# A change to a kernel

A Trainium2 kernel in raw Bass. Each change is traced through the code before it is run; then its result is given, and at the end why.

## The inputs

From the reference program:

~~~python
kernel_name = 'mk_cond_resid_d4_seqx_r4_e9d981'
~~~

The reference program's inputs, by name, type and shape:

~~~text
x: float32 [8, 256, 512]
cond_2048: float32 [8, 512]
L0_cond_b: float32 [512]
L1_cond_coupling: float32 [512, 512]
L1_cond_bias: float32 [512]
L2_cond_Wq: float32 [16, 256, 16]
L2_cond_Wk: float32 [16, 256, 16]
L2_cond_Wv: float32 [16, 256, 16]
L2_cond_Wo: float32 [256, 256]
L3_cond_W_emb: float32 [512, 1024]
L3_cond_b_emb: float32 [1024]
L3_cond_g_norm: float32 [512]
L3_cond_W_qkv: float32 [512, 1536]
L3_cond_g_q: float32 [32]
L3_cond_g_k: float32 [32]
L3_cond_W_out: float32 [512, 512]
~~~

## The kernel

This version passes the check below. Parts that the changes do not touch are left out, as marked.

~~~python
from contextlib import ExitStack
import concourse.bass as bass
from concourse import mybir
F32 = mybir.dt.float32
F16 = mybir.dt.float16
I32 = mybir.dt.int32
ALU = mybir.AluOpType
ACT = mybir.ActivationFunctionType
AX = mybir.AxisListType
RMAX = bass.bass_isa.ReduceOp.max
P = 128
DT = 0.01
H = DT / 2
# ... lines 14 to 18 left out
    def __init__(self, sem, per, base=0):
        self.sem, self.per, self.base, self.n = sem, per, base, 0
    def by(self, ins):
        self.n += 1
        ins.then_inc(self.sem, 1)
        return self.n
    def wait(self, eng, turn, n):
        eng.wait_ge(self.sem, turn * self.per + (self.base + n))
def build(nc, x, cond, L0_b, coupling, L1_bias, Wq, Wk, Wv, Wo, W_emb, b_emb, g_norm, W_qkv, g_q, g_k,
          W_out, out):
    B, T, D = x.shape
    TAPS = cond.shape[0]
    C = D // P
    TC = T // P
    CB = C * B
    HEADS, DK = Wq.shape[0], Wq.shape[2]
# ... lines 35 to 38 left out
    SCALE3 = float(DH) ** -0.5
    assert (B, C, TC, TAPS, DK, DH) == (8, 4, 2, 8, 16, 32)
    with ExitStack() as ctx:
        def sb(name, shape, dt=F32):
            return ctx.enter_context(nc.sbuf_tensor(name, shape, dt))
        def sem(name):
            return ctx.enter_context(nc.semaphore(name))
        padded = sb("padded_x", [P, (T + TAPS - 1) * CB])
        drive = sb("drive", [P, T, CB])
        trace = sb("trace", [P, (T + 1) * CB])
        c_hi = sb("c_hi", [P, C, D], F16)
        c_lo = sb("c_lo", [P, C, D], F16)
        wqkv = sb("wqkv", [P, C, 3 * D])
# ... lines 52 to 60 stand in the diff
        rows = sb("rows", [16, D])
        cols = sb("cols", [P, C, 16])
        taps = sb("taps", [P, TAPS, CB])
        conv_bias = sb("conv_bias", [P, CB])
        h_sigma = sb("h_sigma", [P, CB])
        neg_bias = sb("neg_bias", [P, C])
        cmax = sb("cmax", [P, 2])
        cmaxb = sb("bias_sum", [P, C])
        ebits = sb("ebits", [P, 2], I32)
        pow2 = sb("pow2", [P, 2])
        cs = sb("consts", [P, 10])
# ... lines 72 to 99 left out
        wo2 = sb("wo2", [P, 2, T])
        fold = sb("fold", [P, DK])
        wo_sum = sb("wo_sum", [DK, T])
        params = sb("params", [P, B, 12])
# ... lines 104 to 106 left out
        k2t = sb("k2t", [P, D])
        v2 = sb("v2", [P, C, DK + 1])
        negmax2 = sb("negmax2", [P, C])
        e2 = sb("e2", [P, C, D])
        rden2 = sb("rden2", [P, C])
        rmask2 = sb("rmask2", [P, C])
        head2 = sb("head2", [P, C, DK])
        head2t = sb("head2t", [DK, D])
        ss3 = sb("ss3", [P, TC])
        ms3 = sb("ms3", [P, TC])
        r3 = sb("r3", [P, TC])
        xnt = sb("xnt", [P, C, T])
        sqs = [sb(f"sq_{i}", [P, D]) for i in range(2)]
        hss = sb("head_ss", [P, 4, NH])
        hms = sb("head_ms", [P, 4, NH])
# ... lines 122 to 127 stand in the diff
        kt = sb("kt", [P, C, T])
        v3h = sb("v3_hi", [P, TC, D], F16)
        v3l = sb("v3_lo", [P, TC, D], F16)
        vmax = sb("v_bound_parts", [P, 4])
        wvmax = sb("wv_max", [P, C])
        vbits = sb("v_exponent", [P, 2], I32)
        vscale = sb("v_scale", [P, 2])
        negmax3 = sb("negmax3", [P, 2, TC])
        e3 = [sb(f"e3_{i}", [P, TC, T]) for i in range(2)]
        e3t_hi = [sb(f"e3t_hi_{i}", [P, TC, T], F16) for i in range(2)]
        e3t_lo = [sb(f"e3t_lo_{i}", [P, TC, T], F16) for i in range(2)]
# ... lines 139 to 141 left out
        bank = [ctx.enter_context(nc.psum_tensor(f"bank{i}", [P, 512], F32)) for i in range(5)]
# ... lines 143 to 148 left out
        s_ld = sem("weights_loaded")
# ... lines 150 to 155 left out
        s_cols = sem("cols_ready")
        s_cm = sem("coupling_max")
        s_cma = sem("coupling_max_all")
        s_ct = sem("coupling_transposed")
        s_cte = sem("coupling_evacuated")
# ... lines 161 to 167 stand in the diff
        s_wos = sem("wo_products")
        s_xl = [sem(f"x_loaded{j}") for j in range(4)]
        s_xt = sem("x_transposed")
        s_xe = [sem(f"x_evacuated{j}") for j in range(2)]
        s_pad = sem("pad_cleared")
        s_drv = sem("drive_ready")
# ... lines 174 to 187 left out
        s_tr = sem("trace_done")
        s_vm = sem("v_bound_parts_ready")
        s_vs = sem("v_scale_ready")
        s_vma = sem("v_bound_parts_all")
# ... lines 192 to 194 left out
        def signal(name, per):
            return Signal(sem(name), per, 1)
        def tail_signals():
# ... lines 198 to 204 stand in the diff
                pv=signal("l2_pv", 1), h2=signal("l2_head", 3), h2t=signal("l2_head_t", 1),
                h2e=signal("l2_head_t_ready", 1), o2=signal("l2_out", 2), x3=signal("x3_ready", 2),
                ss=signal("x3_squares", 2), ms=signal("x3_mean", 1), r3=signal("x3_rms", 1),
                x3n=signal("x3_normed", 2), xnp=signal("xn_transposed", 2), xnt=signal("xnt_ready", 4),
                keep=signal("x3_kept", 1),
                qkv=signal("l3_qkv", 6), sqr=signal("qk_squares", 4), hs=signal("qk_sums", 4),
                hm3=signal("qk_means", 4), hr=signal("qk_rms", 4), qkn=signal("qk_normed", 4),
                v3=signal("v3_hi_ready", 2), v3l=signal("v3_lo_ready", 2), qkp=signal("qk_transposed", 4), qkt=signal("qkt_ready", 6), qkt2=signal("qkt_ready_too", 4),
                s3=signal("l3_scores", NH), m3=signal("l3_max", NH), e3=signal("l3_exp", NH),
                et=signal("l3_probs_t", NH), eth=signal("l3_probs_t_hi", NH), etl=signal("l3_probs_t_lo", NH), pv3=signal("l3_pv", NH),
                rd=signal("l3_rden", 2), on=signal("l3_o_ready", 2), ot=signal("l3_o_t", 2),
                ote=signal("l3_o_t_ready", 2), op=signal("l3_out", 2), rs=signal("res_part", 2),
                res=signal("res_ready", 2), stored=signal("stored", 32))
        S = tail_signals()
# ... lines 219 to 225 stand in the diff
            sp.dma_start(rows[0:B, :], cond).then_inc(s_lr, 16)
            for r, v in ((8, one(L0_b)), (9, one(L1_bias)), (10, one(g_norm)), (11, one(b_emb[0:D])),
                         (12, one(b_emb[D:2 * D])), (15, one(L0_b))):
                sp.dma_start(rows[r:r + 1, :], v).then_inc(s_lr, 16)
            for r, v in ((13, g_q), (14, g_k)):
                sp.dma_start(rows[r:r + 1, :].rearrange("o (h d) -> o h d", d=DH),
# ... lines 232 to 241 stand in the diff
            sp.dma_start(wv2[:], Wv[1].rearrange("(c p) k -> p c k", p=P)).then_inc(s_ld, 16)
# ... lines 243 to 248 stand in the diff
                sp.dma_start(hmask[:], row.to_broadcast([DK, D])).then_inc(S["hm"].sem, 16)
                sp.dma_start(k2t[32:33, :], row).then_inc(S["hm"].sem, 16)
            def store(b):
                for tc in range(TC):
                    S["res"].wait(sp, b, tc + 1)
                    sp.dma_start(out[bass.ds(b, 1), tc * P:(tc + 1) * P, :].rearrange("o t d -> (o t) d"),
                                 res[:, tc]).then_inc(S["stored"].sem, 16)
            masks(0)
            with sp.Fori(0, B - 1) as b:
# ... lines 258 to 260 left out
            sp.wait_ge(S["stored"].sem, 32 * B + 1)
        @block.gpsimd
        def _(pool):
# ... lines 264 to 266 left out
            g.affine_select(out=ident[:], in_=ident[:], compare_op=ALU.not_equal, fill=1.0, base=0,
                            pattern=[[-1, P]], channel_multiplier=1).then_inc(s_id, 1)
            g.memset(wqk2[:], 0.0).then_inc(s_rowz, 1)
# ... lines 270 to 275 stand in the diff
            pool.wait_ge(s_pool, 2)
            g.memset(q2t[32:33, :], 1.0)
            g.memset(k2t[64:65, :], 1.0).then_inc(s_pool, 1)
# ... lines 279 to 281 left out
            pool.wait_ge(s_par, 1)
            pool.wait_ge(s_pool, 3)
            pool.wait_ge(s_pad, 1)
            for e in s_xe:
                pool.wait_ge(e, B + 1)
            ch = Signal(s_pool, 6, 3)
            with pool.Fori(0, T) as t:
                ch.wait(pool, t, 0)
                win = padded[:, bass.ds(t * CB, TAPS * CB)]
                g.tensor_tensor(prod[:], win, taps[:].rearrange("p k c -> p (k c)"), ALU.mult).then_inc(s_pool, 1)
                g.tensor_tensor(xb[:], padded[:, bass.ds(t * CB + (TAPS - 1) * CB, CB)], conv_bias[:],
                                ALU.add).then_inc(s_pool, 1)
                ch.wait(pool, t, 2)
                g.tensor_tensor(half[:], prod[:, 0:4 * CB], prod[:, 4 * CB:8 * CB], ALU.add).then_inc(s_pool, 1)
                ch.wait(pool, t, 3)
                g.tensor_tensor(quart[:], half[:, 0:2 * CB], half[:, 2 * CB:4 * CB], ALU.add).then_inc(s_pool, 1)
                ch.wait(pool, t, 4)
                g.tensor_tensor(conv[:], quart[:, 0:CB], quart[:, CB:2 * CB], ALU.add).then_inc(s_pool, 1)
                ch.wait(pool, t, 5)
                g.tensor_tensor(dsum[:], conv[:], xb[:], ALU.add).then_inc(s_pool, 1)
# ... lines 302 to 307 stand in the diff
                g.partition_all_reduce(vmax[:, 2 + i:3 + i], vmax[:, i:i + 1], P, RMAX).then_inc(s_vma, 1)
            def batch_params(f):
                S["xnt"].wait(pool, f, 0)
                S["h2"].wait(pool, f, 0)
                S["par"].by(g.tensor_copy(par[:], params[:, bass.ds(f, 1), :].rearrange("p o c -> p (o c)")))
            def x3_rms(f):
                S["ms"].wait(pool, f, 1)
                S["r3"].by(g.tensor_tensor(r3[:], ms3[:], halves[:, 0:TC], ALU.pow))
            def back(b):
                S["x3"].wait(pool, b, 2)
                S["rs"].wait(pool, b, 0)
                S["keep"].by(g.tensor_tensor(x3k, x3, ones[:].unsqueeze(2).to_broadcast([P, TC, D]), ALU.mult))
                for i in range(4):
                    S["hm3"].wait(pool, b, i + 1)
                    S["hr"].by(g.tensor_tensor(hr[:, i], hms[:, i], halves[:], ALU.pow))
# ... lines 323 to 328 stand in the diff
            back(B - 1)
        @block.scalar
        def _(act):
# ... lines 332 to 343 stand in the diff
            for j in range(3):
                reg = act.alloc_register(f"tanh_scale{j}")
                act.reg_load(reg, cs[0:1, j:j + 1].bitcast(I32))
                scale.append(reg)
            with act.Fori(0, T) as t:
                step = act.snap(t + 1)
                for k in range(4):
                    src, s = ((q3, scale[2]), (Z[1][:, 0:CB], scale[0]), (Z[2][:, 0:CB], scale[0]),
                              (q4h[:], scale[1]))[k]
                    for x in range(2):
                        act.wait_ge(s_q[k][x], step)
                        a.activation(tanh_hl[:, CH * x:CH * (x + 1), 0:B], r8(src)[:, CH * x:CH * (x + 1)], ACT.Tanh,
                                     scale=s).then_inc(s_hi[k][x], 1)
                        a.activation(tanh_f[:, HALF * x:HALF * (x + 1)], src[:, HALF * x:HALF * (x + 1)], ACT.Tanh,
                                     scale=s).then_inc(s_tf[k][x], 1)
                    if k == 0:
                        act.wait_ge(s_clip, step)
                        a.activation(qsq[:], Z[0][:, 0:CB], ACT.Square, scale=scale[0]).then_inc(s_sq[0], 1)
                        a.activation(trace[:, bass.ds(t * CB, CB)], Z[0][:, 0:CB], ACT.Copy)
                    else:
                        a.activation(qsq[:], src, ACT.Square, scale=s).then_inc(s_sq[k], 1)
# ... lines 365 to 371 stand in the diff
                S["x2"].by(a.copy(x2[:, 0], bank[6][:]))
            def queries_values(f):
                S["proj"].wait(act, f, 1)
                S["st"].wait(act, f, 0)
                S["qkv2"].by(a.activation(q2t[0:DK, :], bank[6][0:DK, :], ACT.Copy, scale=SCALE2))
                S["proj"].wait(act, f, 2)
                S["pv"].wait(act, f, 0)
                S["qkv2"].by(a.copy(v2[:, :, 0:DK], bank[7][:, 0:C * DK].rearrange("p (c k) -> p c k", c=C)))
# ... lines 380 to 394 left out
            def normed_turned(f, b):
                S["par"].wait(act, f, 1)
                if b is not None:
                    S["qkv"].wait(act, b, 6)
                for dc in range(C):
                    if dc % 2 == 0:
                        S["xnp"].wait(act, f, dc // 2 + 1)
                    S["xnt"].by(a.activation(xnt[:, dc], bank[6 + dc // 2][:, (dc % 2) * T:(dc % 2 + 1) * T],
# ... lines 403 to 433 stand in the diff
                        S["et"].wait(act, b, h - 1)
                    for tc in range(TC):
                        e = a.activation(e3[h % 2][:, tc], bank[h % 2][:, tc * T:(tc + 1) * T], ACT.Exp,
# ... lines 437 to 441 left out
                for h in range(NH):
# ... lines 443 to 449 left out
                    if f is not None:
# ... lines 451 to 458 left out
                if f is not None:
                    normed_turned(f, b)
                for tc in range(TC):
                    S["ot"].wait(act, b, tc + 1)
# ... lines 463 to 468 stand in the diff
            head_turned(0)
            x3_squares(0)
# ... lines 471 to 475 left out
        def _(pe):
            mm = nc.tensor.matmul
# ... lines 478 to 483 left out
            with pe.Fori(0, B // 2) as i:
                for j in range(4):
                    pe.wait_ge(s_xl[j], i * 16 + 16)
                    pe.wait_ge(s_xe[j % 2], i * 2 + (j // 2 + 1))
                    for c in range(C):
                        ins = tr(bank[j][:, c * P:(c + 1) * P], xl[j][:, c * P:(c + 1) * P], ident[:])
                    ins.then_inc(s_xt, 1)
            pe.wait_ge(s_lc, 16)
            for mc in range(C):
                pe.wait_ge(s_xe[mc % 2], B + 1)
# ... lines 494 to 510 stand in the diff
                for k in range(4):
                    def lows(x, y):
                        for kc in range(CH * x, CH * (x + 1)):
                            for m in range(CH):
                                mm(ps_prod[y][:, y, m * B:(m + 1) * B],
                                   c_lo[:, kc, (CH * y + m) * P:(CH * y + m + 1) * P], tanh_hl[:, kc, 0:B],
                                   start=(kc == 0 and m == 0), stop=False, skip_group_check=True)
                    def highs(x, y):
                        for m in range(CH):
                            for kc in range(CH * x, CH * (x + 1)):
                                both = tanh_hl[:, kc, :].rearrange("p (s b) -> p s b", s=2)
                                ins = mm(ps_prod[y][:, :, m * B:(m + 1) * B],
                                         c_hi[:, kc, (CH * y + m) * P:(CH * y + m + 1) * P], both,
# ... lines 524 to 536 left out
                    lows(1, 1)
                    highs(1, 1).then_inc(s_mm[k][1], 1)
# ... lines 539 to 545 stand in the diff
                    S["xtr"].by(ins)
            def projections(f):
                S["x2"].wait(pe, f, 2)
                for tc in range(TC):
                    ins = mm(bank[6][:], wqk2[:, tc], x2[:, tc], start=(tc == 0), stop=(tc == TC - 1))
                S["proj"].by(ins)
                for c in range(C):
                    for tc in range(TC):
                        ins = mm(bank[7][:, c * DK:(c + 1) * DK], x2[:, tc, c * P:(c + 1) * P], wv2[:, tc],
                                 start=(tc == 0), stop=(tc == TC - 1))
                S["proj"].by(ins)
            def query_scores(f, n):
                if n == 0:
                    S["qkv2"].wait(pe, f, 2)
                    S["kk"].wait(pe, f, 1)
                    S["hm_done"].wait(pe, f, 2)
                for qc in (2 * n, 2 * n + 1):
                    if qc >= 2:
                        S["mx"].wait(pe, f, qc - 1)
                    S["sc"].by(mm(bank[6 + qc % 2][:], q2t[0:64, qc * P:(qc + 1) * P], k2t[0:64, :], start=True,
                                  stop=True))
# ... lines 567 to 595 left out
            def normed_turns(f):
                for dc in range(C):
                    for tc in range(TC):
                        S["x3n"].wait(pe, f, tc + 1)
                        ins = tr(bank[6 + dc // 2][:, (dc % 2) * T + tc * P:(dc % 2) * T + (tc + 1) * P],
# ... lines 601 to 603 left out
            def back(b, f):
                def qkv(m):
                    tc, j = m // 3, m % 3
                    for dc in range(C):
                        ins = mm(bank[m][:], xnt[:, dc, tc * P:(tc + 1) * P], wqkv[:, dc, j * D:(j + 1) * D],
                                 start=(dc == 0), stop=(dc == C - 1))
# ... lines 610 to 617 stand in the diff
                    S["qkp"].by(ins)
                S["ote"].wait(pe, b, 0)
                S["res"].wait(pe, b, 0)
                S["xnt"].wait(pe, b, 4)
                qkv(0)
# ... lines 623 to 642 stand in the diff
                    c = h // HPC
                    if h >= 2:
                        S["e3"].wait(pe, b, h - 1)
                    for tc in range(TC):
                        ins = mm(bank[h % 2][:, tc * T:(tc + 1) * T], qth[h % HPC][:, c, tc * P:(tc + 1) * P],
                                 kt[:, c, :], start=True, stop=True)
                    S["s3"].by(ins)
                def turn(h):
# ... lines 651 to 654 left out
                    for kc in range(TC):
                        for tc in range(TC):
                            ins = tr(bank[2 + h % 2][:, kc * T + tc * P:kc * T + (tc + 1) * P],
                                     e3[h % 2][:, tc, kc * P:(kc + 1) * P], ident[:])
                    S["et"].by(ins)
                def pv(h):
                    S["etl"].wait(pe, b, h + 1)
                    for tc in range(TC):
                        for n, (kc, e, vv) in enumerate((kc, e, vv) for e, vv in
                                                        ((e3t_lo, v3h), (e3t_hi, v3l), (e3t_hi, v3h))
                                                        for kc in range(TC)):
# ... lines 666 to 674 stand in the diff
                    if h >= 2:
                        pv(h - 2)
                    turn(h)
                    if f is not None:
# ... lines 679 to 692 left out
                for dc in range(C):
                    for tc in range(TC):
                        S["on"].wait(pe, b, tc + 1)
                        ins = tr(bank[dc // 2][:, (dc % 2) * T + tc * P:(dc % 2) * T + (tc + 1) * P],
# ... lines 697 to 700 left out
                for tc in range(TC):
                    for dc in range(C):
                        ins = mm(bank[2 + tc][:], o_t[:, dc, tc * P:(tc + 1) * P], wout[:, dc], start=(dc == 0),
                                 stop=(dc == C - 1))
# ... lines 705 to 710 stand in the diff
            key_scores(0, 0)
            key_scores(0, 1)
# ... lines 713 to 720 left out
        def _(dve):
            v = nc.vector
            STT = v.scalar_tensor_tensor
            chain = [0]
            def link(ins):
                chain[0] += 1
                ins.then_inc(s_vec0, 1)
                dve.wait_ge(s_vec0, chain[0])
            dve.wait_ge(s_lc, 16)
            v.tensor_reduce(cmax[:, 0:1], coup.rearrange("p c m -> p (c m)"), AX.X, ALU.max,
                            apply_absolute_value=True).then_inc(s_cm, 1)
            dve.wait_ge(s_colp, 1)
            v.tensor_copy(cols[:].rearrange("p c r -> p (c r)"), bank[4][:, 0:64]).then_inc(s_cols, 1)
            dve.wait_ge(s_cols, 1)
# ... lines 735 to 749 left out
            link(v.tensor_scalar(neg_bias[:], cols[:, :, 9], -1.0, SHIFT, ALU.mult, ALU.add))
            link(v.tensor_tensor(cmaxb[:], cols[:, :, 8], neg_bias[:], ALU.subtract))
            v.tensor_copy(r8(conv_bias[:]), cmaxb[:].unsqueeze(2).to_broadcast([P, C, B]))
            v.tensor_copy(h_sigma[:], cs[:, 3:4].to_broadcast([P, CB])).then_inc(s_par, 1)
            v.memset(upper[:], BIG)
            v.memset(lower[:], -BIG)
            link(v.tensor_scalar(r8(Z[0][:, 0:CB]), cols[:, :, 0:B], pow2[:, 1:2], None, ALU.mult))
            v.tensor_scalar(q3, Z[0][:, 0:CB], 3.0, None, ALU.mult)
            link(v.tensor_scalar(p3, Z[0][:, 0:CB], cs[:, 8:9], None, ALU.add))
            link(v.tensor_scalar(p3, p3, 3.0, None, ALU.mult))
            link(v.tensor_reduce(of_head[:], ident[:].rearrange("p (r j) -> p r j", j=DH), AX.X, ALU.add))
            link(v.tensor_scalar(gains[:, HPC:HPC + 1], cols[:, 0, 14:15], SCALE3, None, ALU.mult))
            link(v.tensor_scalar(gains[:, 0:HPC], of_head[:], cols[:, 0, 13:14], None, ALU.mult))
# ... lines 763 to 797 stand in the diff
            dve.wait_ge(s_const, 1)
            for x in range(2):
                v.tensor_copy(yv[:, x:x + 1], q3[:, x:x + 1]).then_inc(s_q[0][x], 1)
            def reduced(k, x, step):
# ... lines 802 to 804 left out
                v.tensor_reduce((Z[1], Z[2], q4h, sum3)[k][:, HALF * x:HALF * (x + 1)],
                                ps_half[x].rearrange("p s c -> p c s"), AX.X,
                                ALU.add).then_inc(s_q[(k + 1) % 4][x], 1)
            def clip_above(step):
                dve.wait_ge(s_q[0][0], step)
                dve.wait_ge(s_q[0][1], step)
                STT(unclipped[:], sum3[:], 1.0 / 3.0, upper[:], ALU.mult, ALU.min).then_inc(s_up, 1)
# ... lines 812 to 814 left out
            def low_part(k, x, step):
                dve.wait_ge(s_tf[k][x], step)
                c = slice(CH * x, CH * (x + 1))
                v.tensor_tensor(tanh_hl[:, c, B:2 * B], r8(tanh_f[:])[:, c], tanh_hl[:, c, 0:B],
                                ALU.subtract).then_inc(s_lo[k][x], 1)
            def addend(k, step, dr):
                q, p = Z[k][:, 0:CB], Z[k][:, CB:2 * CB]
                if k == 0:
# ... lines 823 to 827 left out
                    dve.wait_ge(s_drv, step)
                    v.tensor_tensor(q_hd[:], dr, q, ALU.add).then_inc(s_hd[0], 1)
                if k in (1, 2):
                    dve.wait_ge(s_q[k][0], step)
                    dve.wait_ge(s_q[k][1], step)
                    STT(yv[:], p, -BETA, q, ALU.mult, ALU.add).then_inc(s_y[k], 1)
                    low_part(k, 0, step)
                    if k == 1:
                        v.tensor_tensor(acc[:], Z[1][:], Z[0][:], ALU.subtract).then_inc(s_acc[1], 1)
                    else:
                        dve.wait_ge(s_acc[1], step)
                        STT(acc[:], Z[2][:], 2.0, acc[:], ALU.mult, ALU.add).then_inc(s_acc[2], 1)
                    low_part(k, 1, step)
                if k == 3:
# ... lines 842 to 844 left out
                    STT(acc_hd[:], q4h[:], 2.0, acc_d[:], ALU.mult, ALU.add).then_inc(s_hd[3], 1)
                    low_part(3, 0, step)
                    STT(acc[:, CB:2 * CB], p, 1.0 - H * EPSILON * BETA, acc[:, CB:2 * CB], ALU.mult,
                        ALU.add).then_inc(s_accp, 1)
# ... lines 849 to 855 left out
                STT(wv_[:], p, -H, (q_hd, q_hd, q_hd2, acc_hd)[k][:], ALU.mult, ALU.add).then_inc(s_w[k], 1)
                if k == 0:
                    STT(yv[:], p, -BETA, q, ALU.mult, ALU.add).then_inc(s_y[0], 1)
                if k in (1, 2):
                    dve.wait_ge(s_y[k], step)
                    STT(Z[k + 1][:, CB:2 * CB], yv[:], (1, 1, 2)[k] * H * EPSILON, Z[0][:, CB:2 * CB],
                        ALU.mult, ALU.add).then_inc(s_p[k + 1], 1)
# ... lines 863 to 866 left out
                STT(psC[:, 2:4, 0:HALF], cub[:].rearrange("p (x c) -> p x c", x=2), -(1, 1, 1, 2)[k] * H / 3,
                    wv_[:].rearrange("p (x c) -> p x c", x=2), ALU.mult, ALU.add).then_inc(s_b[k], 1)
                if k == 0:
                    dve.wait_ge(s_y[0], step)
                    STT(Z[1][:, CB:2 * CB], yv[:], H * EPSILON, Z[0][:, CB:2 * CB], ALU.mult,
                        ALU.add).then_inc(s_p[1], 1)
            def stages(step, dr):
                for k in range(3):
                    addend(k, step, dr)
                    reduced(k, 0, step)
                    if k == 0:
                        STT(q_hd2[:], Z[0][:, 0:CB], 0.5, dr, ALU.mult, ALU.add).then_inc(s_hd2, 1)
                    if k == 2:
                        dve.wait_ge(s_acc[2], step)
                        v.tensor_tensor(acc_d[:], dr, acc[:, 0:CB], ALU.add).then_inc(s_accd, 1)
# ... lines 882 to 884 left out
            for t_, (q_bound, p_bound) in ((upper, (cs[:, 4:5], cs[:, 6:7])), (lower, (cs[:, 5:6], cs[:, 7:8]))):
                link(v.tensor_copy(t_[:, 0:CB], q_bound.to_broadcast([P, CB])))
                link(v.tensor_copy(t_[:, CB:2 * CB], p_bound.to_broadcast([P, CB])))
            STEPS = 3
            assert (T - 1) % STEPS == 0
            with dve.Fori(0, (T - 1) // STEPS) as turn:
                first = dve.snap(turn * STEPS)
                step = dve.snap(first + 1)
                for i in range(STEPS):
# ... lines 894 to 896 left out
                    stages(step, drive[:, bass.ds(first + (i + 1), 1), :].rearrange("p o c -> p (o c)"))
            reduced(3, 0, T)
# ... lines 899 to 928 stand in the diff
            def keys(f):
                S["proj"].wait(dve, f, 1)
                S["qkv2"].wait(dve, f, 1)
                S["hm"].wait(dve, f, 32)
                S["kk"].by(v.tensor_tensor(k2t[0:DK, :], bank[6][32:32 + DK, :], hmask[:], ALU.mult))
            def query_maxima(f, n):
                for qc in (2 * n, 2 * n + 1):
                    S["sc"].wait(dve, f, qc + 1)
                    S["mx"].by(v.tensor_reduce(negmax2[:, qc:qc + 1], bank[6 + qc % 2][:], AX.X, ALU.max, negate=True))
# ... lines 938 to 952 left out
            def x3_mean(f):
                S["ss"].wait(dve, f, 2)
                S["ms"].by(v.tensor_scalar(ms3[:], ss3[:], 1.0 / D, RMS_EPS, ALU.mult, ALU.add))
            def x3_normed(f):
                S["r3"].wait(dve, f, 1)
                S["xnp"].wait(dve, f, 0)
                for tc in range(TC):
                    S["x3n"].by(v.tensor_scalar(x3n[:, tc], x3[:, tc], r3[:, tc:tc + 1], None, ALU.mult))
            def back(b, f):
                def head_queries(tc):
                    S["qkt"].wait(dve, b, 3 * tc + 2)
                    for r in (2, 3):
# ... lines 965 to 975 stand in the diff
                    S["qkn"].by(v.tensor_tensor(qkn[i % 2][:].rearrange("p (h d) -> p h d", d=DH),
                                                bank[i // 2 * 3 + i % 2][:].rearrange("p (h d) -> p h d", d=DH),
                                                hr[:, i].unsqueeze(2).to_broadcast([P, NH, DH]), ALU.mult))
                def values_low(tc):
# ... lines 980 to 1002 stand in the diff
                                               AX.X, ALU.max, negate=True))
                maxima(0)
                maxima(1)
                for h in range(NH):
# ... lines 1007 to 1011 left out
                    S["etl"].by(v.tensor_tensor(e3t_lo[h % 2][:].rearrange("p k t -> p (k t)"), bank[2 + h % 2][:],
                                                e3t_hi[h % 2][:].rearrange("p k t -> p (k t)"), ALU.subtract))
                    if f is not None:
# ... lines 1015 to 1028 left out
                for tc in range(TC):
                    S["on"].by(v.tensor_tensor(o_sb[:, tc].rearrange("p (h d) -> p h d", d=DH),
                                               bank[4 + tc][:].rearrange("p (h d) -> p h d", d=DH),
                                               rden3[:, tc].unsqueeze(2).to_broadcast([P, NH, DH]), ALU.mult))
# ... lines 1033 to 1035 left out
                for tc in range(TC):
                    S["rs"].by(v.tensor_tensor(res[:, tc], o_sb[:, tc], x3k[:, tc], ALU.add))
                for tc in range(TC):
# ... lines 1039 to 1047 stand in the diff
            x3_sum(0)
            x3_mean(0)
            x3_normed(0)
# ... lines 1051 to 1053 left out
        for name, signal_ in S.items():
            assert name in ("hm", "stored") or signal_.n == 2 * signal_.per, name
# ... lines 1056 to 1073 left out
~~~

## The check

Each version is built for the chip and then run in the instruction-level simulator with its race detector on. The run must end, and the outputs must be finite and agree with the reference within bounds. A version can fail by a data race, a semaphore race, a deadlock, NaN or inf, wrong values, a read of memory that it has not written, or a refusal by the build. The simulator fills memory that was never written with NaN and refuses most reads of bytes that still belong to an earlier tile.

## Change 1, to the kernel above

~~~diff
--- before.py
+++ after.py
@@ -52,9 +52,8 @@
         wout = sb("wout", [P, C, D])
         ident = sb("ident", [P, P])
         coup = trace[:, 0:C * D].rearrange("p (c m) -> p c m", c=C)
-        coup_t = trace[:, C * D:2 * C * D].rearrange("p (c n) -> p c n", c=C)
-        wemb = trace[:, 2 * C * D:4 * C * D].rearrange("p (c n) -> p c n", c=C)
         tiles = padded[:, 0:8 * TC * D].rearrange("p (i t d) -> p i t d", i=8, t=TC)
+        wemb = tiles[:, 4:8].rearrange("p i t d -> p (i t d)").rearrange("p (c n) -> p c n", c=C)
         x2t = tiles[:, 0].rearrange("p t d -> p (t d)").rearrange("p (c t) -> p c t", c=C)
         x2, x3, x3n, o_sb, res, x3k = (tiles[:, i] for i in range(1, 7))
         o_t = tiles[:, 7].rearrange("p t d -> p (t d)").rearrange("p (c t) -> p c t", c=C)
@@ -122,6 +121,7 @@
         hr = sb("head_r", [P, 4, NH])
         halves = sb("minus_half", [P, NH])
         ones = sb("ones", [P, 1])
+        factors = sb("factors", [P, 2])
         qkn = [sb(f"qkn_{i}", [P, D]) for i in range(2)]
         qth = [c_.rearrange("p c m -> p (c m)").bitcast(F32).rearrange("p (c t) -> p c t", c=C)
                for c_ in (c_hi[:], c_lo[:])] + [sb(f"qt_{i}", [P, C, T]) for i in (2, 3)]
@@ -161,7 +161,8 @@
         s_vec0 = sem("vector_chain_prep")
         s_par = sem("conv_params_ready")
         s_const = sem("consts_ready")
-        s_chi = sem("c_hi_ready")
+        s_hic = sem("coupling_hi_ready")
+        s_chi = sem("state_and_coupling_ready")
         s_emb = sem("emb_products")
         s_prm = sem("params_ready")
         s_fold = sem("fold_ready")
@@ -198,7 +199,7 @@
             return dict(
                 hm=signal("hmask_loaded", 32), hm_done=signal("mask_row_ready", 2),
                 par=signal("batch_params", 1),
-                x2t=signal("x2t_ready", 5), xtr=signal("x2_transposed", 2), x2=signal("x2_ready", 2),
+                x2t=signal("x2t_ready", 4), xtr=signal("x2_transposed", 2), x2=signal("x2_ready", 2),
                 proj=signal("l2_proj", 2), qkv2=signal("l2_qkv_ready", 2),
                 kk=signal("l2_keys_ready", 1), sc=signal("l2_scores", 4), mx=signal("l2_max", 4), mt=signal("l2_max_row", 1),
                 mrow=signal("l2_max_ready", 1), st=signal("l2_scores_t", 4), e2=signal("l2_exp", 4),
@@ -219,7 +220,8 @@
         MAX_ROW, KEY_SCORES, WEIGHTED, HEAD_TURNED, L2_OUT = 0, (2, 4), 6, 8, 10
         @block.sync
         def _(sp):
-            for signal_ in (s_xt, *s_xe, *(one_.sem for one_ in S.values())):
+            sp.sem_inc(s_xt, 4)
+            for signal_ in (*s_xe, *(one_.sem for one_ in S.values())):
                 sp.sem_inc(signal_, 1)
             sp.dma_start(coup, coupling.rearrange("(c p) m -> p c m", p=P)).then_inc(s_lc, 16)
             one = lambda a: a.rearrange("(o d) -> o d", o=1)
@@ -232,10 +234,9 @@
                              one(v).unsqueeze(1).to_broadcast([1, NH, DH])).then_inc(s_lr, 16)
             with sp.Fori(0, B // 2) as i:
                 for j in range(4):
-                    sp.wait_ge(s_xt, i * 4 + 1)
+                    sp.wait_ge(s_xt, i * 4 + (j + 1))
                     sp.dma_start(xl[j], x[bass.ds(i * 2 + j // 2, 1), (j % 2) * P:(j % 2 + 1) * P, :]
                                  .rearrange("o t d -> (o t) d")).then_inc(s_xl[j], 16)
-            sp.dma_start(wemb, W_emb.rearrange("(c p) n -> p c n", p=P)).then_inc(s_ld, 16)
             sp.wait_ge(s_rowz, 1)
             sp.dma_start(wqk2[:, :, 0:DK], Wq[1].rearrange("(c p) k -> p c k", p=P)).then_inc(s_ld, 16)
             sp.dma_start(wqk2[:, :, 32:32 + DK], Wk[1].rearrange("(c p) k -> p c k", p=P)).then_inc(s_ld, 16)
@@ -243,6 +244,8 @@
             sp.dma_start(wo2[:], Wo.rearrange("(c p) t -> p c t", p=P)).then_inc(s_ld, 16)
             sp.dma_start(wqkv[:], W_qkv.rearrange("(c p) n -> p c n", p=P)).then_inc(s_ld, 16)
             sp.dma_start(wout[:], W_out.rearrange("(c p) n -> p c n", p=P)).then_inc(s_ld, 16)
+            sp.wait_ge(s_drv, T)
+            sp.dma_start(wemb, W_emb.rearrange("(c p) n -> p c n", p=P)).then_inc(s_ld, 16)
             def masks(f):
                 S["st"].wait(sp, f, 0)
                 row = cond[bass.ds(f, 1), :]
@@ -270,6 +273,8 @@
             g.memset(padded[:, 0:(TAPS - 1) * CB], 0.0).then_inc(s_pad, 1)
             g.memset(halves[:], -0.5)
             g.memset(ones[:], 1.0)
+            g.memset(factors[:, 0:1], 1.0 / H)
+            g.memset(factors[:, 1:2], -1e30)
             g.memset(q2t[:], 0.0)
             g.memset(k2t[:], 0.0)
             g.memset(v2[:], 1.0).then_inc(s_pool, 1)
@@ -302,6 +307,29 @@
                 ch.wait(pool, t, 6)
                 g.tensor_tensor(drive[:, bass.ds(t, 1), :].rearrange("p o c -> p (o c)"), dsum[:], h_sigma[:],
                                 ALU.mult).then_inc(s_drv, 1)
+            pool.wait_ge(s_drv, T)
+            pool.wait_ge(s_tr, 1)
+            tr3 = trace[:, CB:(T + 1) * CB].rearrange("p (t c b) -> p b c t", c=C, b=B)
+            dr3 = drive[:].rearrange("p t (c b) -> p b c t", b=B)
+            def x2_features(f):
+                S["r3"].wait(pool, f, 0)
+                S["hm"].wait(pool, f, 32)
+                row = k2t[32:33, :]
+                S["hm_done"].by(g.tensor_tensor(row, ones[32:33, :].to_broadcast([1, D]), row, ALU.subtract))
+                S["hm_done"].wait(pool, f, 1)
+                S["hm_done"].by(g.tensor_tensor(row, row, factors[32:33, 1:2].to_broadcast([1, D]), ALU.mult))
+                S["hm_done"].wait(pool, f, 2)
+                S["xtr"].wait(pool, f, 0)
+                flat = x2t.rearrange("p c t -> p (c t)")
+                S["x2t"].by(g.tensor_tensor(x2t, dr3[:, bass.ds(f, 1)].rearrange("p o c t -> p (o c) t"),
+                                            factors[:, 0:1].unsqueeze(2).to_broadcast([P, C, T]), ALU.mult))
+                S["x2t"].wait(pool, f, 1)
+                S["x2t"].by(g.tensor_tensor(x2t, tr3[:, bass.ds(f, 1)].rearrange("p o c t -> p (o c) t"), x2t, ALU.add))
+                S["x2t"].wait(pool, f, 2)
+                S["x2t"].by(g.tensor_tensor(flat, flat, cs[:, 0:1].to_broadcast([P, C * T]), ALU.mult))
+                S["x2t"].wait(pool, f, 3)
+                S["x2t"].by(g.tensor_tensor(x2t, x2t, neg_bias[:].unsqueeze(2).to_broadcast([P, C, T]), ALU.add))
+            x2_features(0)
             pool.wait_ge(s_prm, 1)
             pool.wait_ge(s_vm, 1)
             for i in range(2):
@@ -323,6 +351,7 @@
             batch_params(0)
             x3_rms(0)
             with pool.Fori(0, B - 1) as b:
+                x2_features(b + 1)
                 back(b)
                 batch_params(b + 1)
                 x3_rms(b + 1)
@@ -332,12 +361,16 @@
             a = nc.scalar
             with act.Fori(0, B // 2) as i:
                 for j in (1, 3):
-                    act.wait_ge(s_xt, i * 4 + (j + 2))
+                    act.wait_ge(s_xt, i * 4 + (j + 5))
                     bb, tc = i * 2 + j // 2, j % 2
                     dst = padded[:, (TAPS - 1 + tc * P) * CB:(TAPS - 1 + (tc + 1) * P) * CB] \
                         .rearrange("p (t c b) -> p b c t", c=C, b=B)
                     a.copy(dst[:, bass.ds(bb, 1)].rearrange("p o c t -> p (o c) t"),
                            bank[j][:].rearrange("p (c t) -> p c t", c=C)).then_inc(s_xe[1], 1)
+            act.wait_ge(s_par, 1)
+            for mc in range(C):
+                act.wait_ge(s_ct, mc + 1)
+                a.activation(c_hi[:, mc], bank[mc][:], ACT.Copy, scale=cs[:, 3:4]).then_inc(s_hic, 1)
             a.preload_act_table(ACT.Tanh)
             act.wait_ge(s_const, 1)
             scale = []
@@ -365,7 +398,6 @@
             act.wait_ge(s_clip, T + 1)
             a.activation(trace[:, T * CB:(T + 1) * CB], Z[0][:, 0:CB], ACT.Copy).then_inc(s_tr, 1)
             a.preload_act_table(ACT.Exp)
-            act.wait_ge(s_vs, 1)
             def x2_first(f):
                 S["xtr"].wait(act, f, 1)
                 S["x3"].wait(act, f, 0)
@@ -403,31 +435,35 @@
                                              ACT.Identity, bias=par[:, 8 + dc:9 + dc], scale=par[:, 4 + dc:5 + dc]))
             def back(b, f):
                 def squares(i):
-                    S["qkv"].wait(act, b, i // 2 * 3 + i % 2 + 1)
+                    S["qkv"].wait(act, b, i + 1)
                     if i >= 2:
                         S["hs"].wait(act, b, i - 1)
                     S["sqr"].by(a.activation(sqs[i % 2][:], bank[i // 2 * 3 + i % 2][:], ACT.Square))
                 def values(tc):
-                    S["qkv"].wait(act, b, tc * 3 + 3)
+                    S["qkv"].wait(act, b, tc + 5)
                     S["pv3"].wait(act, b, 0)
                     S["v3"].by(a.activation(v3h[:, tc], bank[tc * 3 + 2][:], ACT.Copy, scale=vscale[:, 0:1]))
                 squares(0)
                 if f is not None:
                     x2_first(f)
                 squares(1)
-                values(0)
+                squares(2)
                 if f is not None:
                     queries_values(f)
-                squares(2)
                 squares(3)
-                values(1)
-                for i in range(4):
+                def turned(i):
                     tc, j = i // 2, i % 2
                     S["qkp"].wait(act, b, i + 1)
                     for r in ((0, 1), (HPC,))[j]:
                         S["qkt"].by(a.activation((*qth, kt)[r][:, :, tc * P:(tc + 1) * P],
                                                  bank[tc * 3 + j][:].rearrange("p (c t) -> p c t", c=C), ACT.Copy,
                                                  scale=gains[:, r:r + 1]))
+                turned(0)
+                turned(1)
+                values(0)
+                turned(2)
+                turned(3)
+                values(1)
                 def exps(h):
                     S["m3"].wait(act, b, h + 1)
                     if h >= 2:
@@ -463,6 +499,7 @@
                     S["ote"].by(a.copy(o_t[:, 2 * tc:2 * tc + 2], bank[tc][:].rearrange("p (c t) -> p c t", c=2)))
             x2_first(0)
             queries_values(0)
+            act.wait_ge(s_vs, 1)
             max_row(0)
             key_exps(0, 0)
             key_exps(0, 1)
@@ -494,17 +531,6 @@
                 for n in range(C):
                     ins = tr(bank[mc][:, n * P:(n + 1) * P], coup[:, n, mc * P:(mc + 1) * P], ident[:])
                 ins.then_inc(s_ct, 1)
-            pe.wait_ge(s_ld, 16 * 7)
-            pe.wait_ge(s_cols, 1)
-            for n in range(2 * C):
-                for c in range(C):
-                    ins = mm(bank[4][:, 64 + n * B:64 + (n + 1) * B], wemb[:, c, n * P:(n + 1) * P], cols[:, c, 0:B],
-                             start=(c == 0), stop=(c == C - 1))
-            ins.then_inc(s_emb, 1)
-            pe.wait_ge(s_fold, 1)
-            for c in range(2):
-                ins = mm(bank[7][0:DK, 0:T], fold[:], wo2[:, c], start=(c == 0), stop=(c == 1))
-            ins.then_inc(s_wos, 1)
             pe.wait_ge(s_chi, 2)
             with pe.Fori(0, T) as t:
                 step = pe.snap(t + 1)
@@ -539,7 +565,7 @@
             pe.wait_ge(s_q[0][1], T + 1)
             def x2_turns(f):
                 S["xnt"].wait(pe, f, 0)
-                S["x2t"].wait(pe, f, 5)
+                S["x2t"].wait(pe, f, 4)
                 for tc in range(TC):
                     for c in range(C):
                         ins = tr(bank[6 + tc][:, c * P:(c + 1) * P], x2t[:, c, tc * P:(tc + 1) * P], ident[:])
@@ -610,8 +636,6 @@
                     S["qkv"].by(ins)
                 def qk_turns(i):
                     S["qkn"].wait(pe, b, i + 1)
-                    if i == 2:
-                        S["v3l"].wait(pe, b, 1)
                     for c in range(C):
                         ins = tr(bank[i // 2 * 3 + i % 2][:, c * P:(c + 1) * P], qkn[i % 2][:, c * P:(c + 1) * P],
                                  ident[:])
@@ -623,20 +647,20 @@
                 if f is not None:
                     x2_turns(f)
                 qkv(1)
+                qkv(3)
+                if f is not None:
+                    projections(f)
+                qkv(4)
+                if f is not None:
+                    query_scores(f, 0)
                 qkv(2)
-                if f is not None:
-                    projections(f)
-                qkv(3)
-                qkv(4)
-                if f is not None:
-                    query_scores(f, 0)
-                qkv(5)
                 qk_turns(0)
                 qk_turns(1)
-                if f is not None:
-                    query_scores(f, 1)
+                qkv(5)
                 qk_turns(2)
                 qk_turns(3)
+                if f is not None:
+                    query_scores(f, 1)
                 S["qkt"].wait(pe, b, 6)
                 S["qkt2"].wait(pe, b, 4)
                 def scores(h):
@@ -666,9 +690,9 @@
                             ins = mm(bank[4 + tc][:, h * DH:(h + 1) * DH], e[h % 2][:, kc, tc * P:(tc + 1) * P],
                                      vv[:, kc, h * DH:(h + 1) * DH], start=(n == 0), stop=(n == 3 * TC - 1))
                     S["pv3"].by(ins)
-                S["v3l"].wait(pe, b, 2)
                 scores(0)
                 scores(1)
+                S["v3l"].wait(pe, b, 2)
                 for h in range(NH):
                     if h + 2 < NH:
                         scores(h + 2)
@@ -705,6 +729,17 @@
                     S["op"].by(ins)
             x2_turns(0)
             projections(0)
+            pe.wait_ge(s_ld, 16 * 7)
+            pe.wait_ge(s_cols, 1)
+            for n in range(2 * C):
+                for c in range(C):
+                    ins = mm(bank[4][:, 64 + n * B:64 + (n + 1) * B], wemb[:, c, n * P:(n + 1) * P], cols[:, c, 0:B],
+                             start=(c == 0), stop=(c == C - 1))
+            ins.then_inc(s_emb, 1)
+            pe.wait_ge(s_fold, 1)
+            for c in range(2):
+                ins = mm(bank[5][0:DK, 0:T], fold[:], wo2[:, c], start=(c == 0), stop=(c == 1))
+            ins.then_inc(s_wos, 1)
             query_scores(0, 0)
             query_scores(0, 1)
             max_row(0)
@@ -763,35 +798,16 @@
             v.tensor_reduce(fold[:], ident[:].rearrange("p (a j) -> p j a", j=DK), AX.X, ALU.add).then_inc(s_fold, 1)
             with dve.Fori(0, B // 2) as i:
                 for j in (0, 2):
-                    dve.wait_ge(s_xt, i * 4 + (j + 2))
+                    dve.wait_ge(s_xt, i * 4 + (j + 5))
                     bb, tc = i * 2 + j // 2, j % 2
                     dst = padded[:, (TAPS - 1 + tc * P) * CB:(TAPS - 1 + (tc + 1) * P) * CB] \
                         .rearrange("p (t c b) -> p b c t", c=C, b=B)
                     v.tensor_copy(dst[:, bass.ds(bb, 1)].rearrange("p o c t -> p (o c) t"),
                                   bank[j][:].rearrange("p (c t) -> p c t", c=C)).then_inc(s_xe[0], 1)
             for mc in range(C):
-                dve.wait_ge(s_ct, mc + 1)
-                link(v.tensor_scalar(coup_t[:, mc], bank[mc][:], H, pow2[:, 1:2], ALU.mult, ALU.mult))
-                link(v.tensor_copy(c_hi[:, mc], coup_t[:, mc]))
-                ins = v.tensor_tensor(c_lo[:, mc], coup_t[:, mc], c_hi[:, mc], ALU.subtract)
+                dve.wait_ge(s_hic, mc + 1)
+                ins = STT(c_lo[:, mc], bank[mc][:], cs[:, 3:4], c_hi[:, mc], ALU.mult, ALU.subtract)
             ins.then_inc(s_chi, 1)
-            dve.wait_ge(s_emb, 1)
-            emb = bank[4][:, 64:64 + 2 * CB].rearrange("p (n b) -> p n b", b=B)
-            pr = params[:].rearrange("p b n -> p n b")
-            v.tensor_copy(pr[:, 0:4], cols[:, :, 0:B])
-            bc = lambda r: cols[:, :, r:r + 1].to_broadcast([P, C, B])
-            v.tensor_tensor(pr[:, 8:12], emb[:, 4:8], bc(12), ALU.add)
-            link(v.tensor_tensor(pr[:, 4:8], emb[:, 0:4], bc(11), ALU.add))
-            link(v.tensor_scalar(pr[:, 4:8], pr[:, 4:8], 1.0, None, ALU.add))
-            v.tensor_tensor(pr[:, 4:8], pr[:, 4:8], bc(10), ALU.mult).then_inc(s_prm, 1)
-            dve.wait_ge(s_prm, 1)
-            dve.wait_ge(s_ld, 16 * 7)
-            v.tensor_reduce(vmax[:, 0:1], params[:, :, 4:12], AX.XY, ALU.max,
-                            apply_absolute_value=True)
-            link(v.tensor_reduce(wvmax[:], wqkv[:, :, 2 * D:3 * D], AX.X, ALU.max, apply_absolute_value=True))
-            v.tensor_reduce(vmax[:, 1:2], wvmax[:], AX.X, ALU.max).then_inc(s_vm, 1)
-            dve.wait_ge(s_wos, 1)
-            link(v.tensor_copy(wo_sum[:], bank[7][0:DK, 0:T]))
             v.tensor_scalar(q3, Z[0][:, 0:CB], 3.0, None, ALU.mult).then_inc(s_chi, 1)
             v.tensor_scalar(cs[:, 9:10], two_e, 2.0 ** -14 / H, None, ALU.mult).then_inc(s_const, 1)
             dve.wait_ge(s_chi, 2)
@@ -899,30 +915,6 @@
             reduced(3, 1, T)
             clip_above(T + 1)
             clip_below(T + 1)
-            dve.wait_ge(s_vma, 2)
-            link(v.tensor_scalar(vscale[:, 1:2], vmax[:, 2:3], (D ** 0.5 + 1) * 1.01 * D, vmax[:, 3:4], ALU.mult,
-                                 ALU.mult))
-            link(v.tensor_scalar(vscale[:, 1:2], vscale[:, 1:2], 2.0 ** -100, 2.0 ** 100, ALU.max, ALU.min))
-            link(v.tensor_scalar(vbits[:, 0:1], vscale[:, 1:2].bitcast(I32), 0x7F800000, None, ALU.bitwise_and))
-            link(v.tensor_scalar(vbits[:, 1:2], vbits[:, 0:1], -1.0, float(254 << 23), ALU.mult, ALU.add))
-            v.tensor_scalar(vscale[:, 0:1], vbits[:, 1:2].bitcast(F32), 2.0 ** 14, None,
-                            ALU.mult).then_inc(s_vs, 1)
-            dve.wait_ge(s_vs, 1)
-            dve.wait_ge(s_tr, 1)
-            tr3 = trace[:, CB:(T + 1) * CB].rearrange("p (t c b) -> p b c t", c=C, b=B)
-            dr3 = drive[:].rearrange("p t (c b) -> p b c t", b=B)
-            def x2_features(f):
-                S["hm"].wait(dve, f, 32)
-                S["hm_done"].by(v.tensor_scalar(k2t[32:33, :], k2t[32:33, :], -1.0, 1.0, ALU.mult, ALU.add))
-                S["hm_done"].wait(dve, f, 1)
-                S["hm_done"].by(v.tensor_scalar(k2t[32:33, :], k2t[32:33, :], -1e30, None, ALU.mult))
-                S["xtr"].wait(dve, f, 0)
-                for c in range(C):
-                    S["x2t"].by(v.tensor_scalar(x2t[:, c], dr3[:, bass.ds(f, 1), c].rearrange("p o t -> p (o t)"),
-                                                cs[:, 9:10], neg_bias[:, c:c + 1], ALU.mult, ALU.add))
-                S["x2t"].wait(dve, f, 4)
-                S["x2t"].by(STT(x2t, tr3[:, bass.ds(f, 1)].rearrange("p o c t -> p (o c) t"), cs[:, 0:1], x2t,
-                                ALU.mult, ALU.add))
             def x2_second(f):
                 S["xtr"].wait(dve, f, 2)
                 S["x2"].by(v.tensor_copy(x2[:, 1], bank[7][:]))
@@ -965,11 +957,12 @@
                         S["qkt2"].by(v.tensor_scalar(qth[r][:, :, tc * P:(tc + 1) * P],
                                                      bank[tc * 3][:].rearrange("p (c t) -> p c t", c=C),
                                                      gains[:, r:r + 1], None, ALU.mult))
-                def normed(i):
+                def sums(i):
                     S["sqr"].wait(dve, b, i + 1)
                     S["hs"].by(v.tensor_reduce(hss[:, i], sqs[i % 2][:].rearrange("p (h d) -> p h d", d=DH), AX.X, ALU.add))
                     S["hs"].wait(dve, b, i + 1)
                     S["hm3"].by(v.tensor_scalar(hms[:, i], hss[:, i], 1.0 / DH, RMS_EPS, ALU.mult, ALU.add))
+                def normed(i):
                     S["hr"].wait(dve, b, i + 1)
                     if i >= 2:
                         S["qkp"].wait(dve, b, i - 1)
@@ -980,23 +973,26 @@
                     S["v3"].wait(dve, b, tc + 1)
                     S["v3l"].by(STT(v3l[:, tc], bank[tc * 3 + 2][:], vscale[:, 0:1], v3h[:, tc], ALU.mult,
                                     ALU.subtract))
-                if f is not None:
-                    x2_features(f)
+                sums(0)
+                if f is not None:
                     x2_second(f)
+                sums(1)
                 normed(0)
                 normed(1)
-                values_low(0)
+                sums(2)
                 if f is not None:
                     keys(f)
+                sums(3)
                 normed(2)
+                normed(3)
                 if f is not None:
                     query_maxima(f, 0)
                 head_queries(0)
-                normed(3)
+                values_low(0)
+                head_queries(1)
                 values_low(1)
                 if f is not None:
                     query_maxima(f, 1)
-                head_queries(1)
                 def maxima(h):
                     S["s3"].wait(dve, b, h + 1)
                     S["m3"].by(v.tensor_reduce(negmax3[:, h % 2], bank[h % 2][:].rearrange("p (q k) -> p q k", k=T),
@@ -1039,9 +1035,34 @@
                     S["rs"].wait(dve, b, tc + 1)
                     S["op"].wait(dve, b, tc + 1)
                     S["res"].by(v.tensor_tensor(res[:, tc], bank[2 + tc][:], res[:, tc], ALU.add))
-            x2_features(0)
             x2_second(0)
             keys(0)
+            dve.wait_ge(s_emb, 1)
+            emb = bank[4][:, 64:64 + 2 * CB].rearrange("p (n b) -> p n b", b=B)
+            pr = params[:].rearrange("p b n -> p n b")
+            v.tensor_copy(pr[:, 0:4], cols[:, :, 0:B])
+            bc = lambda r: cols[:, :, r:r + 1].to_broadcast([P, C, B])
+            v.tensor_tensor(pr[:, 8:12], emb[:, 4:8], bc(12), ALU.add)
+            link(v.tensor_tensor(pr[:, 4:8], emb[:, 0:4], bc(11), ALU.add))
+            link(v.tensor_scalar(pr[:, 4:8], pr[:, 4:8], 1.0, None, ALU.add))
+            v.tensor_tensor(pr[:, 4:8], pr[:, 4:8], bc(10), ALU.mult).then_inc(s_prm, 1)
+            dve.wait_ge(s_prm, 1)
+            dve.wait_ge(s_ld, 16 * 7)
+            v.tensor_reduce(vmax[:, 0:1], params[:, :, 4:12], AX.XY, ALU.max,
+                            apply_absolute_value=True)
+            link(v.tensor_reduce(wvmax[:], wqkv[:, :, 2 * D:3 * D], AX.X, ALU.max, apply_absolute_value=True))
+            v.tensor_reduce(vmax[:, 1:2], wvmax[:], AX.X, ALU.max).then_inc(s_vm, 1)
+            dve.wait_ge(s_wos, 1)
+            link(v.tensor_copy(wo_sum[:], bank[5][0:DK, 0:T]))
+            dve.wait_ge(s_vma, 2)
+            link(v.tensor_scalar(vscale[:, 1:2], vmax[:, 2:3], (D ** 0.5 + 1) * 1.01 * D, vmax[:, 3:4], ALU.mult,
+                                 ALU.mult))
+            link(v.tensor_scalar(vscale[:, 1:2], vscale[:, 1:2], 2.0 ** -100, 2.0 ** 100, ALU.max, ALU.min))
+            link(v.tensor_scalar(vbits[:, 0:1], vscale[:, 1:2].bitcast(I32), 0x7F800000, None, ALU.bitwise_and))
+            link(v.tensor_scalar(vbits[:, 1:2], vbits[:, 0:1], -1.0, float(254 << 23), ALU.mult, ALU.add))
+            v.tensor_scalar(vscale[:, 0:1], vbits[:, 1:2].bitcast(F32), 2.0 ** 14, None,
+                            ALU.mult).then_inc(s_vs, 1)
+            dve.wait_ge(s_vs, 1)
             query_maxima(0, 0)
             query_maxima(0, 1)
             head(0)
~~~

### Trace

1. The diff, in order.
- `coup_t` goes; `wemb` moves from `trace` to `tiles[:, 4:8]` of `padded`.
- `factors` [P,2] and semaphore `s_hic` are added; `x2t` becomes 4 per batch.
- `s_xt` starts at 4; the SP, ACT and DVE waits on it are renumbered.
- The W_emb DMA moves behind `sp.wait_ge(s_drv, T)`.
- `x2_features` moves from DVE to Pool.
- `c_hi` is made on ACT, `c_lo` in one DVE STT.
- ACT's `s_vs` wait moves down.
- The layer-3 order of qkv, squares, turns and sums changes; a `v3l` wait goes and another moves.
- On PE, `s_ld`, `s_cols`, the emb product and the fold product (bank 7 to bank 5) move after `projections(0)`. On DVE, the parameter and `vscale` work moves after `keys(0)`.

2. Does `s_xt` still count correctly? SP waits i*4+(j+1): at i=0 the values are 1..4, all met by the initial 4. At i=1, j=0 the value 5 means transpose 0 is done, so `xl[0]` is free; at i=3, j=3 the value is 16, meaning transpose 11, the previous use of `xl[3]`. ACT's i*4+(j+5) gives 6 at i=0, j=1, which is 4 plus two transposes. DVE at j=0 gets 5. All name their own transpose. PE increments only after `s_xl`, which follows SP's `sem_inc`. Closed.

3. Does `wemb` fit and stay alive? It needs 4*1024 = 4096 floats, and tiles 4..7 give 4*2*512 = 4096, ending at 8192 of padded's 263*32 = 8416. Pool's last read of `padded` feeds the last `s_drv`, so the DMA comes after it. Tiles 4..7 are o_sb, res, x3k and o_t, first written in `back(0)`; x3k is written by Pool after `s_prm`, which follows `s_emb`. Nothing overwrites it early.

4. Coupling split. ACT waits `s_par`, then `s_ct` mc+1, reads bank mc with `cs[:, 3:4]`, and increments `s_hic`. DVE waits mc+1, then reads the same bank with one PSUM input. ACT at mc+1 and DVE at mc are on different banks, which the Trainium skill's page on PSUM says do not collide. PE starts on c_hi and c_lo after `s_chi` 2, which follows both. The constant must equal H*pow2; the same `cs[:, 3:4]` scales `drive`. It is the only reading that keeps drive and coupling in one unit, though its definition is left out.

5. `x2_features` on Pool. The result is (drive/H + trace)*cs0 + neg_bias, four increments, and PE waits 4. `factors` is memset by Pool before the v2 memset whose `s_pool` increment is waited. cs0 is ordered through `s_const`, ACT and `s_tr`; neg_bias through `s_par`. All operands are SBUF. The mask is (1-row)*-1e30, as before, with waits 1 and 2 between dependent operations. For f=1, r3 waits 2, which `x3_rms(0)` supplies; xtr waits 3, the previous batch's two turns plus base. The build's count is 8 = 2*4. No fault.

6. Layer-3 order. PE issues m = 0,1,3,4,2,5, so squares(0..3) match qkv counts 1..4 and values(tc) match 5 and 6. qkt counts are 2,3 after turned(0), turned(1) and 5,6 after turned(2), turned(3); head_queries waits 2 and 5. `sqs` reuse is held by hs 1 and 2, `qkn` reuse by qkp 1 and 2. scores(0), scores(1) write banks 0 and 1 after qkt 6 and qkt2 4; turn(0) writes bank 2 after the moved `v3l` 2, and pv writes 4 and 5 later still. Removing the i==2 wait exposes nothing, since qk_turns(2) writes bank 3, whose readers squares(2) and normed(2) precede qkn 3.

7. Can this order deadlock? query_scores(f,0) needs qkv2 (ACT, after squares(2), which needs hs 1) and kk (DVE, after sums(2)); none of them needs a later PE step. normed(2) needs qkp 1, which PE reaches once kk exists, and keys precedes it on DVE. query_scores(f,1) needs mx 1, reached after normed(3). In the prologue, PE's emb needs `s_ld` 112: Wq, Wk, Wv, Wo, W_qkv, W_out and W_emb are seven DMAs, none behind a late signal other than `s_drv`. Then DVE, Pool's `s_vma`, DVE's `s_vs` and ACT follow. No cycle.

8. Which other reads did the moved `pe.wait_ge(s_ld, 16 * 7)` cover? Before the change PE executed it ahead of the time loop, hence ahead of `projections(0)`. Afterwards the order is `x2_turns(0)`, `projections(0)`, then the wait. `projections` reads `wqk2[:, tc]` and `wv2[:, tc]`, written by SP DMAs whose only completion signal is `s_ld`. Its own wait is only `S["x2"].wait(pe, f, 2)`.

9. Is the weight DMA ordered another way? x2's two increments come from ACT's x2_first and DVE's x2_second. DVE's two `s_ld` waits are now merged behind `keys(0)`, after x2_second. ACT waited `s_vs` before x2_first, which followed DVE's `s_ld` wait; that too is now after queries_values(0). Pool's x2_features waits `s_drv`, `s_tr`, r3, hm and xtr. The first four do not follow any `s_ld` wait; xtr's start value is SP's.

10. Does hm close it? The mask DMAs are issued by SP after the weight DMAs, but SP never waits `s_ld`. The skill's DMA page states that completion is not FIFO per issuing engine and that two DMAs on one queue are not ordered; only the full completion count says the data landed. `sp.wait_ge(s_drv, T)` waits for Pool, not for those transfers. `s_rowz` orders the memset before the DMA, not the DMA before PE. The remaining left-out lines sit in unchanged code; a wait there is not shown.

11. Weighing. Numerically the weights would land long before the time loop's 256 steps end, so values may be right, yet the accesses have no semaphore path. The DMA writes of `wqk2` and `wv2` against the matmul reads in `projections(0)` are unordered on the printed lines in every schedule. The counts, banks and reordering elsewhere close. The forecast is a data race on those weight buffers.

Verdict before the run: it fails with a data race (chance of passing: 17 in 100).

### Result

The version passed the check.

## Why change 1 passed

A near version failed with a data race:

~~~text
RaceCondition: Serialization hazard (Pool instruction with Q7 core 0 reading SBUF partitions 32-47 then Pool instruction with Q7 core 2 reading SBUF partitions 32-47): the earlier instruction is Pool instruction #2070 and engine Pool is only synchronized with Pool instructions through #2069 when the current instruction issues; two Q7 cores both reading, or both writing, the same 16 SBUF partitions at the same time can corrupt data and hang the Pool engine (seen on trn2 hardware). Make the Pool engine wait for the earlier instruction's completion before it issues the current one.
Earlier instruction:
[cut]
~~~

From that version to this one:

~~~diff
--- before.py
+++ after.py
@@ -308,8 +308,10 @@
                 g.tensor_tensor(drive[:, bass.ds(t, 1), :].rearrange("p o c -> p (o c)"), dsum[:], h_sigma[:],
                                 ALU.mult).then_inc(s_drv, 1)
+            pool.wait_ge(s_drv, T)
             pool.wait_ge(s_tr, 1)
             tr3 = trace[:, CB:(T + 1) * CB].rearrange("p (t c b) -> p b c t", c=C, b=B)
             dr3 = drive[:].rearrange("p t (c b) -> p b c t", b=B)
             def x2_features(f):
+                S["r3"].wait(pool, f, 0)
                 S["hm"].wait(pool, f, 32)
                 row = k2t[32:33, :]
@@ -317,4 +319,5 @@
                 S["hm_done"].wait(pool, f, 1)
                 S["hm_done"].by(g.tensor_tensor(row, row, factors[32:33, 1:2].to_broadcast([1, D]), ALU.mult))
+                S["hm_done"].wait(pool, f, 2)
                 S["xtr"].wait(pool, f, 0)
                 flat = x2t.rearrange("p c t -> p (c t)")
~~~

The riskiest place is the move of `x2_features` to Pool. The row operations work on `k2t[32:33, :]`. Cores count from the operand's start partition, so core 0 handles that slice. The next operation, `x2t` from `dr3` times `factors`, starts at partition 0, so core 2 covers partitions 32-47. Nothing in the data ties the two together, since `x2t` reads neither row operation's output.

The line that keeps them apart is `S["hm_done"].wait(pool, f, 2)`. The near version lacks it. It also lacks the waits on `s_drv` and `r3`, but those stand between a Pool operation that starts at partition 0 and the first row operation, which is core 2 before core 0, not the order that the message reports. The message gives core 0 reading 32-47, then core 2 reading 32-47, synchronized only through #2069 while #2070 is the earlier instruction. That likely makes #2069 the first row operation, covered by `S["hm_done"].wait(pool, f, 1)`, and #2070 the second. The deciding rule, two Q7 cores on the same 16 partitions at once, comes from the message.

The weights hold too. Pool waits for `hm` in full before producing `x2t`. The `hmask` DMA writes `DK` = 16 partitions from a 16-row broadcast, so likely k = 16. The Trainium skill's DMA page says each engine's increment lands after all its earlier writes, which covers `wqk2` and `wv2`. No chip run shows this.

The trace in hindsight. Step 10 went wrong. It said `hm` could not order the weight DMAs because completion "is not FIFO per issuing engine". The page's example is a later k = 1 DMA behind an earlier k = 16 one. The `hmask` transfer goes to `hmask[:]` from `row.to_broadcast([DK, D])`, with `DK` asserted 16. By the page's rule that likely uses all sixteen engines, and each posts its strongly ordered increment. Counting k would have shown a path: weights, `hm`, Pool's `x2t`, PE's `xtr`, `x2`, `projections(0)`. Step 9 listed the `hm` wait but looked only for an `s_ld` wait behind it. It also spoke of two DVE `s_ld` waits being merged, where the diff moves a single one. Step 11's "no semaphore path" and the verdict rest on step 10 and fall with it.

Step 5 also erred: it called wait 2 a wait "between dependent operations" and ended "No fault" without mapping cores to partitions. The operation after that wait does not depend on the row. The start at partition 32 against a start at 0 was in the printed code. Its "No fault" still holds for this version, because the wait is there.

To carry over. Before calling an earlier DMA unordered, count the engines of the later DMA on the same queue that is waited on.
